# A change to a kernel

A Trainium2 kernel in raw Bass. Each change is traced through the code before it is run; then its result is given, and at the end why.

## The kernel

This version passes the check below. Parts that the changes do not touch are left out, as marked.

~~~python
from contextlib import ExitStack
import concourse.bass as bass
from concourse import mybir
ALU = mybir.AluOpType
ACT = mybir.ActivationFunctionType
AX = mybir.AxisListType.X
F32 = mybir.dt.float32
BF16 = mybir.dt.bfloat16
U32 = mybir.dt.uint32
P = 128
B, T, D = 16, 112, 256
S, SC, C = 375, 3, 125
# ... lines 13 to 77 left out
def l0_attention(nc, k, a, xd):
    with ExitStack() as ctx:
# ... lines 80 to 197 left out
        with nc.Block(no_gpsimd_drain=True) as block:
# ... lines 199 to 610 left out
            def _(dve):
# ... lines 612 to 671 left out
                def finish(b, g):
                    dve.wait_ge(o_full, b.b * NH + g + 1)
                    nc.vector.reciprocal(rden[:, g % 2, :], psO[:, :, DH]).then_inc(rden_done, 1)
                    dve.wait_ge(rden_done, b.b * NH + g + 1)
                    nc.vector.tensor_tensor(
                        attn[:, bass.ds(b.b, 1), g * QH * DH:(g + 1) * QH * DH].rearrange("p o (h d) -> p (o h) d", d=DH),
                        psO[:, :, 0:DH], rden[:, g % 2, :].unsqueeze(2).broadcast_to([T, QH, DH]), ALU.mult).then_inc(o_free, 1)
# ... lines 679 to 688 left out
                def emit(p, b, n, ws, x, l):
# ... lines 690 to 692 left out
                    for s in range(NJ):
# ... lines 694 to 703 left out
                        if row is not None and s % 2 == 1:
                            finish(row, g)
# ... lines 706 to 1362 left out
HB = B // 2
NB1 = (2 * HB * T - E1 - (2 * HB * T - E1) % P) // P + E1
MOST = -(-HB * T // P)
class Ready:
    def __init__(self, nc, k, ctx):
# ... lines 1368 to 1376 left out
        self.bexp = sb("bexp", [1, 2, NB1], mybir.dt.int32)
        self.trib = sb("trib", [T, 2, T], BF16)
        self.order, self.ones = sb("order", [T, E1], F32), sb("ones", [T, E1], F32)
        self.iota = sb("iota", [T, MOST + NB1], F32)
# ... lines 1381 to 1390 left out
        self.of, self.bexf = sb("of", [1, NB1, E1], F32), sb("bexf", [1, NB1], F32)
# ... lines 1392 to 1425 left out
def bases(nc, f, link, h):
# ... lines 1427 to 1432 left out
    link(ts(f.base[:], f.base[:], float(P), float(h * NB1 * P), ALU.mult, ALU.add))
# ... lines 1434 to 1440 left out
def block_experts(nc, f, link, h):
    link(nc.vector.tensor_tensor(f.of[:], f.iota[0:1, MOST:].unsqueeze(2).broadcast_to([1, NB1, E1]),
                                 f.incl[0:1].unsqueeze(1).broadcast_to([1, NB1, E1]), ALU.is_ge))
# ... lines 1444 to 1450 left out
def l1_attention(nc, k, a, yd, xd, f1, ahead):
    with ExitStack() as ctx:
# ... lines 1453 to 1495 left out
        iota_i = sb("iotai", [T, MOST + NB1], mybir.dt.int32)
# ... lines 1497 to 1528 left out
        with nc.Block(no_gpsimd_drain=True) as block:
# ... lines 1530 to 1555 left out
            def _(pool):
# ... lines 1557 to 1574 left out
                for i in range(FIRST, LAST):
# ... lines 1576 to 1591 left out
                    if i == 1:
                        nc.gpsimd.iota(iota_i[:, 0:MOST], pattern=[[P, MOST]], base=0, channel_multiplier=0).then_inc(iota_done, 1)
                        nc.gpsimd.iota(iota_i[:, MOST:], pattern=[[1, NB1]], base=0, channel_multiplier=0).then_inc(iota_done, 1)
# ... lines 1595 to 1905 left out
                    if i == RANK:
                        dve.wait_ge(rank_read, 1)
                        bases(nc, f1, link, 0)
                    if i == FIRST:
                        query_weights()
                    if i == -3:
                        value_weights()
                        x_low(0, X2, xt_hi, xt_lo)
                    if i == 0:
                        front(4)
                    if batch(i + 5) and i != -1:
                        front(i + 5)
                    if batch(i - 1):
                        b = i - 1
                        nc.vector.reciprocal(rden[:, b:b + 1], den[:, b:b + 1]).then_inc(rden_done, 1)
                        dve.wait_ge(y1_full, b + 1)
                        dve.wait_ge(rden_done, b + 1)
                        stt(k.xs[:, b, :], k.ps[:T, Y1, :D], rden[:, b:b + 1], k.xs[:, b, :], ALU.mult, ALU.add).then_inc(y1_used, 1)
                        dve.wait_ge(y1_used, b + 1)
                        nc.vector.bn_stats(stats3[:, b, :], k.xs[:, b, :]).then_inc(st3_done, 1)
                        dve.wait_ge(st3_done, b + 1)
                        nc.vector.bn_aggr(mv3[:, b, :], stats3[:, b, :]).then_inc(var3_done, 1)
                        if b % 2 == 1:
                            p = b // 2
                            dve.wait_ge(var3_done, b + 1)
                            ts(v3[:, two(p)], mv3[:, two(p), 1], LN_EPS, None, ALU.add).then_inc(v3_ready, 1)
                    if i % 2 == 0 and 0 < (i + 2) // 2 < NP:
                        x_low((i + 2) // 2, X2, xt_hi, xt_lo)
                    if i % 2 == 0 and pair((i - 4) // 2):
                        x_low((i - 4) // 2, X3, xt3_hi, xt3_lo)
                    if i == 2:
                        router()
                    if i == 4:
                        dve.wait_ge(iota_done, 2)
                        nc.vector.tensor_copy(f1.iota[:], iota_i[:]).then_inc(made, 1)
                        dve.wait_ge(tri_done, 2)
                        nc.vector.tensor_copy(f1.trib[:, 0, :], tri[:]).then_inc(made, 1)
                        nc.vector.memset(f1.trib[:, 1, :], 1.0).then_inc(made, 1)
                        nc.vector.memset(f1.Mb[:, HB, :], 0.0).then_inc(made, 1)
                        nc.vector.memset(f1.ones[:], 1.0).then_inc(made, 1)
                        for e in range(E1):
                            nc.vector.memset(f1.order[:, e:e + 1], float(E1 - e)).then_inc(made, 1)
                    if i == RANK:
                        places(nc, f1, link, 0).then_inc(pos_done, 1)
                    if i == RANK + 1:
                        block_experts(nc, f1, link, 0).then_inc(pos_done, 1)
                    if i == 8:
                        dve.wait_ge(vec_in, 64)
                        ts(f1.on[:], f1.on[:], k.tg_f[:T, 1:2], None, ALU.mult).then_inc(on_done, 1)
                dve.wait_ge(log_full, NP)
                nc.vector.tensor_copy(f1.logits[:, f1.half(1)], logits[:, f1.half(1), :]).then_inc(log_done, 1)
                dve.wait_ge(log_done, 2)
def l1_experts(nc, k, a, f1, xd, yd):
    with ExitStack() as ctx:
        sb = lambda name, shape, dt: k.sb("f1_" + name, shape, dt, ctx)
        sem = lambda name: k.sem("f1_" + name)
        w1, w2, ln, on = f1.w1, f1.w2, f1.ln, f1.on
        BLOCKS = 2 * NB1
        RING, AHEAD = 4, 6
        xg = sb("xg", [P, RING, D], F32)
        xgT = [sb(f"xgT{p}", [P, 2, KD, P], BF16) for p in ("hi", "lo")]
        stats, mv = sb("stats", [P, 2, 6], F32), sb("mv", [P, 2, 2], F32)
        std, rstd, shift, eps = (sb(n, [P, 2], F32) for n in ("std", "rstd", "shift", "eps"))
        warm = sb("warm", [P, 1], F32)
        z = sb("z", [P, 2, HID], F32)
        rf = sb("rf", [P, 2, HM, P], F32)
        rh, rl = sb("rh", [P, 2, HM, P], BF16), sb("rl", [P, 2, HM, P], BF16)
        yo = sb("yo", [P, 3, D], F32)
        yg = sb("yg", [T, 2, B, D], F32)
        acc = sb("acc", [T, B, D], F32)
        fstats, fmv = sb("fstats", [T, B, 6], F32), sb("fmv", [T, B, 2], F32)
        fstd, frstd = sb("fstd", [T, B], F32), sb("frstd", [T, B], F32)
        xg_in, y_st = [sem(f"xgin{i}") for i in range(RING)], [sem(f"yst{i}") for i in range(3)]
        yg_in = [sem(f"ygin{b}") for b in range(B)]
        (eps_set, x_full, x_hi, x_lo, up_full, st_done, var_done, std_done, rstd_done, shift_done, z_done, t_full, relu_done,
         r_hi, r_lo, y_full, y_out, exp_ready, exp_done, mb_done, rank_done, rank_read, pos_done, bexp_done, step,
         gates_done, beta_done, first_done, sum_done, fst_done, fvar_done, fstd_done, frstd_done, scale_done, x_done, stored, warmed) = (
            sem(s) for s in ("epsset", "xfull", "xhi", "xlo", "upfull", "st", "var", "std", "rstd", "shift", "z", "tfull",
                             "relu", "rhi", "rlo", "yfull", "yout", "expready", "exp", "mb", "rankdone", "rankread", "pos",
                             "bexp", "step", "gates", "beta", "first", "sum", "fst", "fvar", "fstd", "frstd", "scale",
                             "x", "stored", "warmed"))
        rank = k.ps[:T, 5, D:D + (HB + 1) * E1].rearrange("p (b e) -> p b e", e=E1)
        block_at = lambda n: n if 0 <= n < BLOCKS else None
        STEPS = range(-2, BLOCKS + 5)
        GATES, RANK, PLACE, SCATTER = 0, 1, 2, 3
        GATHER, COMBINE = NB1 + 4, NB1 + 6
        gathers_of = lambda n: (n - GATHER) // 2 if n >= GATHER and (n - GATHER) % 2 == 0 and (n - GATHER) // 2 < HB else None
        first_of = lambda n: (n - COMBINE) // 2 if n >= COMBINE and (n - COMBINE) % 2 == 0 and (n - COMBINE) // 2 < HB else None
        second_of = lambda n: first_of(n - 1)
        STORE = NB1 + 11
        with nc.Block(no_gpsimd_drain=True) as block:
            @block.sync
            def _(sp):
                def store(j):
                    sp.wait_ge(x_done, j + 1)
                    sp.dma_start(a["out"][j], k.xs[:, j, :]).then_inc(stored, 16)
                late = list(range(B))
                for b in range(BLOCKS + AHEAD):
                    if b < BLOCKS:
                        if b % NB1 == 0:
                            sp.wait_ge(k.dispatched, 16 * 2 * HB * (b // NB1 + 1))
                        if b >= RING:
                            sp.wait_ge(x_full, b - RING + 1)
                        sp.dma_start(xg[:, b % RING, :], xd[b * P:(b + 1) * P, :]).then_inc(xg_in[b % RING], 16)
                    d = b - AHEAD
                    if d >= 0:
                        sp.wait_ge(y_out, d + 1)
                        sp.dma_start(yd[d * P:(d + 1) * P, :], yo[:, d % 3, :]).then_inc(y_st[d % 3], 16)
                    if b >= STORE and (b - STORE) % 2 == 0:
                        store(late.pop(0))
                for j in late:
                    store(j)
                sp.wait_ge(stored, 16 * B)
            @block.tensor
            def _(pe):
                expert = {}
                def expert_of(s):
                    return pe.value_load(f1.bexp[0:1, s // NB1, s % NB1:s % NB1 + 1], min_val=0, max_val=E1 - 1)
                def turned(g):
                    pe.wait_ge(xg_in[g % RING], 16 * (g // RING + 1))
                    at_least(pe, x_lo, g - 1)
                    for t in range(KD):
                        last = nc.tensor.transpose(k.ps[:, 6 + g % 2, t * P:(t + 1) * P], xg[:, g % RING, t * P:(t + 1) * P], k.ident[:])
                    last.then_inc(x_full, 1)
                def up(s):
                    pe.wait_ge(x_lo, s + 1)
                    at_least(pe, z_done, s - 1)
                    e = expert[s]
                    three_products(nc, k.ps[:, s % 2, :], [(xgT[0][:, s % 2, t, :], xgT[1][:, s % 2, t, :]) for t in range(KD)],
                                   [tuple(w[:, bass.ds(e, 1), t, :].rearrange("p o n -> p (o n)") for w in w1)
                                    for t in range(KD)]).then_inc(up_full, 1)
                def turn_hidden(t):
                    pe.wait_ge(z_done, t + 1)
                    at_least(pe, relu_done, HM * (t - 1))
                    for m in range(HM):
                        last = nc.tensor.transpose(k.ps[:, 2 + t % 2, m * P:(m + 1) * P], z[:, t % 2, m * P:(m + 1) * P], k.ident[:])
                    last.then_inc(t_full, 1)
                def down(m):
                    pe.wait_ge(r_lo, m + 1)
                    at_least(pe, y_out, m - 1)
                    if m == 1:
                        pe.wait_ge(rank_read, 1)
                    e = expert.pop(m)
                    three_products(nc, k.ps[:, 4 + m % 2, 0:D], [(rh[:, m % 2, i, :], rl[:, m % 2, i, :]) for i in range(HM)],
                                   [tuple(w[:, bass.ds(e, 1), i, :].rearrange("p o n -> p (o n)") for w in w2)
                                    for i in range(HM)]).then_inc(y_full, 1)
                expert[0] = expert_of(0)
                for n in STEPS:
                    g, s, t, m = (block_at(n + d) for d in (2, 0, -1, -2))
                    if n == RANK:
                        pe.wait_ge(mb_done, 1)
                        rank_products(nc, f1, rank).then_inc(rank_done, 1)
                    if s is not None:
                        up(s)
                        if s + 1 < BLOCKS:
                            if s + 1 == NB1:
                                pe.wait_ge(bexp_done, 1)
                            expert[s + 1] = expert_of(s + 1)
                    if t is not None:
                        turn_hidden(t)
                    if g is not None:
                        turned(g)
                    if m is not None:
                        down(m)
            @block.scalar
            def _(act):
                act.wait_ge(eps_set, 1)
                def x_high(g):
                    act.wait_ge(x_full, g + 1)
                    at_least(act, up_full, g - 1)
                    nc.scalar.activation(xgT[0][:, g % 2], k.ps[:, 6 + g % 2, 0:KD * P].rearrange("p (t n) -> p t n", t=KD),
                                         ACT.Copy).then_inc(x_hi, 1)
                def deviation(s):
                    act.wait_ge(var_done, s + 1)
                    at_least(act, rstd_done, s - 1)
                    nc.scalar.activation(std[:, s % 2:s % 2 + 1], mv[:, s % 2, 1:2], ACT.Sqrt, bias=eps[:, 0:1]).then_inc(std_done, 1)
                def relu(t, e, chunks):
                    for i in chunks:
                        nc.scalar.activation(rf[:, t % 2, i, :], k.ps[:, 2 + t % 2, i * P:(i + 1) * P], ACT.Relu,
                                             bias=ln[:, 1, bass.ds(e, 1), i], scale=ln[:, 0, bass.ds(e, 1), i]).then_inc(relu_done, 1)
                def normed(s):
                    act.wait_ge(shift_done, s + 1)
                    at_least(act, t_full, s - 1)
                    nc.scalar.activation(z[:, s % 2, :], k.ps[:, s % 2, :], ACT.Identity, bias=shift[:, s % 2:s % 2 + 1],
                                         scale=rstd[:, s % 2:s % 2 + 1]).then_inc(z_done, 1)
                def first(j):
                    if j == 0:
                        act.wait_ge(gates_done, 1)
                    act.wait_ge(yg_in[j], 32)
                    nc.scalar.activation(acc[:, j, :], yg[:, 0, j, :], ACT.Copy, scale=f1.gate[:, 0, j:j + 1]).then_inc(first_done, 1)
                def last_deviation(j):
                    act.wait_ge(fvar_done, j + 1)
                    nc.scalar.activation(fstd[:, j:j + 1], fmv[:, j, 1:2], ACT.Sqrt, bias=eps[:T, 0:1]).then_inc(fstd_done, 1)
                act.wait_ge(exp_ready, 1)
                nc.scalar.activation(f1.EX[:], f1.L[:], ACT.Exp).then_inc(exp_done, 1)
                nc.scalar.activation(warm[:], eps[:, 0:1], ACT.Sqrt).then_inc(warmed, 1)
                for n in STEPS:
                    g, s, t = (block_at(n + d) for d in (2, 0, -1))
                    if t is not None:
                        if t == NB1:
                            act.wait_ge(bexp_done, 1)
                        e = act.value_load(f1.bexp[0:1, t // NB1, t % NB1:t % NB1 + 1], min_val=0, max_val=E1 - 1)
                        act.wait_ge(t_full, t + 1)
                        at_least(act, r_lo, t - 1)
                        relu(t, e, range(0, HM // 2))
                    if s is not None:
                        deviation(s)
                    if t is not None:
                        relu(t, e, range(HM // 2, HM))
                    if s is not None:
                        normed(s)
                    if g is not None:
                        x_high(g)
                    if first_of(n) is not None:
                        first(first_of(n))
                    if second_of(n) is not None:
                        last_deviation(second_of(n))
                for j in range(HB, B + 1):
                    if j < B:
                        first(j)
                    if j > HB:
                        last_deviation(j - 1)
            @block.gpsimd
            def _(pool):
                rows = [(i, b) for b in range(HB, B) for i in range(2)]
                def low(t):
                    pool.wait_ge(r_hi, t + 1)
                    at_least(pool, y_full, t - 1)
                    nc.gpsimd.tensor_tensor(rl[:, t % 2], rf[:, t % 2], rh[:, t % 2], ALU.subtract).then_inc(r_lo, 1)
                def scatter(i, b):
                    nc.gpsimd.indirect_dma_start(
                        out=xd, out_offset=bass.IndirectOffsetOnAxis(f1.pos[:, i, b:b + 1], 0),
                        in_=k.xn[:, b, :], in_offset=None, bounds_check=NBLK * P - 1, oob_is_err=True).then_inc(k.dispatched, 16)
                def gather(j):
                    written = NB1 if j < HB else BLOCKS
                    for i in range(2):
                        nc.gpsimd.indirect_dma_start(
                            out=yg[:, i, j, :], out_offset=None, in_=yd[0:written * P, :],
                            in_offset=bass.IndirectOffsetOnAxis(f1.pos[:, i, j:j + 1], 0),
                            bounds_check=written * P - 1, oob_is_err=True).then_inc(yg_in[j], 16)
                def add_beta(j):
                    nc.gpsimd.tensor_tensor(k.xs[:, j, :], k.xs[:, j, :], on[:, 1, :], ALU.add).then_inc(beta_done, 1)
                plain = list(range(B))
                for n in STEPS:
                    t = block_at(n - 1)
                    if t is not None:
                        low(t)
                    if n == SCATTER:
                        pool.wait_ge(pos_done, 1)
                    if n >= SCATTER and rows:
                        scatter(*rows.pop(0))
                        scatter(*rows.pop(0))
                    elif plain and n >= 1:
                        add_beta(plain.pop(0))
                    if gathers_of(n) is not None:
                        j = gathers_of(n)
                        if j == 0:
                            for i in range(3):
                                pool.wait_ge(y_st[i], 16 * len(range(i, NB1, 3)))
                        gather(j)
                for i in range(3):
                    pool.wait_ge(y_st[i], 16 * len(range(i, BLOCKS, 3)))
                for j in range(HB, B):
                    gather(j)
            @block.vector
            def _(dve):
                link = linker(dve, step)
                tt, ts, stt = nc.vector.tensor_tensor, nc.vector.tensor_scalar, nc.vector.scalar_tensor_tensor
                nc.vector.memset(eps[:], LN_EPS).then_inc(eps_set, 1)
                def x_low(g):
                    dve.wait_ge(x_hi, g + 1)
                    tt(xgT[1][:, g % 2], k.ps[:, 6 + g % 2, 0:KD * P].rearrange("p (t n) -> p t n", t=KD), xgT[0][:, g % 2],
                       ALU.subtract).then_inc(x_lo, 1)
                def moments(s):
                    dve.wait_ge(up_full, s + 1)
                    nc.vector.bn_stats(stats[:, s % 2, :], k.ps[:, s % 2, :]).then_inc(st_done, 1)
# ... lines 2182 to 2187 stand in the diff
                    dve.wait_ge(rstd_done, s + 1)
                    stt(shift[:, s % 2:s % 2 + 1], mv[:, s % 2, 0:1], -1.0, rstd[:, s % 2:s % 2 + 1],
                        ALU.mult, ALU.mult).then_inc(shift_done, 1)
                def high(t):
                    dve.wait_ge(relu_done, HM * t + HM)
                    at_least(dve, y_full, t - 1)
                    nc.vector.tensor_copy(rh[:, t % 2], rf[:, t % 2]).then_inc(r_hi, 1)
                def out(m):
                    dve.wait_ge(y_full, m + 1)
                    if m >= 3:
                        dve.wait_ge(y_st[m % 3], 16 * (m // 3))
                    nc.vector.tensor_copy(yo[:, m % 3, :], k.ps[:, 4 + m % 2, 0:D]).then_inc(y_out, 1)
                def combine(j):
# ... lines 2201 to 2206 stand in the diff
                    nc.vector.bn_aggr(fmv[:, j, :], fstats[:, j, :]).then_inc(fvar_done, 1)
# ... lines 2208 to 2213 stand in the diff
                    dve.wait_ge(scale_done, j + 1)
                    dve.wait_ge(beta_done, j + 1)
                    stt(k.xs[:, j, :], acc[:, j, :], frstd[:, j:j + 1], k.xs[:, j, :], ALU.mult, ALU.add).then_inc(x_done, 1)
                shifted_logits(nc, k, f1, link, 1, f1.logits[:, f1.half(1)]).then_inc(exp_ready, 1)
                dve.wait_ge(exp_ready, 1)
                pick_first(nc, f1, link, 1)
                pick_second(nc, f1, link, 1).then_inc(mb_done, 1)
                for n in STEPS:
                    g, s, t, m = (block_at(n + d) for d in (2, 0, -1, -2))
                    if n == RANK:
                        dve.wait_ge(rank_done, 1)
# ... lines 2225 to 2230 stand in the diff
                        out(m)
                    if g is not None:
                        x_low(g)
                    if n == GATES:
                        dve.wait_ge(exp_done, 1)
                        gates(nc, f1, link).then_inc(gates_done, 1)
                        dve.wait_ge(gates_done, 1)
                    if n == PLACE:
                        dve.wait_ge(rank_read, 1)
                        bases(nc, f1, link, 1)
# ... lines 2241 to 2254 stand in the diff
        @block.sync
        def _(sp):
            sp.dma_start(out.rearrange("b t d -> t b d"), k.xs[:]).then_inc(stored, 16)
            sp.wait_ge(stored, 16)
def build(nc, a, out, stages=4):
    a = dict(a, out=out)
    with ExitStack() as ctx:
        k = Core(nc, ctx)
        xd = nc.dram_tensor("f0_xd", (NBLK * P, D), F32, kind="Internal").ap()
        yd = nc.dram_tensor("f0_yd", (NBLK * P, D), F32, kind="Internal").ap()
        l0_attention(nc, k, a, xd)
        k.release()
        ahead = Ahead(nc, k, ctx)
        if stages >= 2:
            l0_experts(nc, k, a, xd, yd, k.filled, ahead)
            k.release()
        if stages >= 3:
            ahead.features(k, ctx, "a1_cT")
            f1 = Ready(nc, k, ctx)
            l1_attention(nc, k, a, yd, xd, f1, ahead)
            k.release()
        if stages >= 4:
            y1 = nc.dram_tensor("f1_yd", (2 * NB1 * P, D), F32, kind="Internal").ap()
            l1_experts(nc, k, a, f1, xd, y1)
        else:
            store(nc, k, out)
def kernel(**inputs):
    import numpy as np
    import concourse.bacc as bacc
    from concourse import mybir as m
    from concourse.bass_utils import run_bass_kernel_spmd
    keep = np.ascontiguousarray
    by_feature = lambda v: keep(np.reshape(v, (KD, P)).T)
    of = {n: np.asarray(v) for n, v in inputs.items()}
    a = {"x": of["x"], "ctx": of["ctx_1024"], "ctxT": np.transpose(of["ctx_1024"], (0, 2, 1)),
         "g_xattn": of["g_xattn"], "g_ffn": of["g_ffn"], "L1_Wk": of["L1_xattn_Wk"]}
    for n in ("Wq", "Wk", "Wv"):
        a["L0_" + n] = np.reshape(np.transpose(of["L0_xattn_" + n], (1, 0, 2)), (D, D))
    a["L0_Wo"] = of["L0_xattn_Wo"]
    for n in ("Wq", "Wv"):
        a["L1_" + n] = of["L1_xattn_" + n]
    a["L1_Wo"] = of["L1_xattn_Wo"].T
    for layer in ("L0", "L1"):
        for n in ("bq", "bk", "bv"):
            a[f"{layer}_{n}"] = by_feature(of[f"{layer}_xattn_{n}"])
        a[f"{layer}_bo"] = of[f"{layer}_xattn_bo"]
    for n in ("router_w", "w1", "w2", "w1_s", "w2_s"):
        a["F0_" + n] = of["L0_ffn_" + n]
    for n in ("rms_w", "rms_w_s"):
        v = of["L0_ffn_" + n]
        a["F0_" + n] = np.transpose(np.reshape(v, (v.shape[0], KD, P)), (2, 0, 1))
    for n in ("w1", "w2", "on_g", "on_b"):
        a["F1_" + n] = of["L1_ffn_" + n]
    a["F1_router_w"] = of["L1_ffn_router_w"].T
    for n in ("rn_g", "rn_b"):
        a["F1_" + n] = by_feature(of["L1_ffn_" + n])
    for n in ("ln_g", "ln_b"):
        a["F1_" + n] = np.transpose(np.reshape(of["L1_ffn_" + n], (E1, HM, P)), (2, 0, 1))
    a = {n: keep(v) for n, v in a.items()}
    nc = bacc.Bacc("TRN2", target_bir_lowering=False, num_devices=1)
    args = {n: nc.dram_tensor(n, v.shape, m.dt.from_np(v.dtype), kind="ExternalInput").ap() for n, v in a.items()}
    out = nc.dram_tensor("out", (B, T, D), m.dt.float32, kind="ExternalOutput").ap()
    build(nc, args, out)
    return run_bass_kernel_spmd(nc, [a], core_ids=[0]).results[0]["out"]
~~~

## The check

Each version is built for the chip and then run in the instruction-level simulator with its race detector on. The run must end, and the outputs must be finite and agree with the reference within bounds. A version can fail by a data race, a semaphore race, a deadlock, NaN or inf, wrong values, a read of memory that it has not written, or a refusal by the build. The simulator fills memory that was never written with NaN and refuses most reads of bytes that still belong to an earlier tile.

## Change 1, to the kernel above

~~~diff
--- before.py
+++ after.py
@@ -2182,6 +2182,7 @@
                     at_least(dve, std_done, s - 1)
                     dve.wait_ge(st_done, s + 1)
                     nc.vector.bn_aggr(mv[:, s % 2, :], stats[:, s % 2, :]).then_inc(var_done, 1)
+                def shifted(s):
                     dve.wait_ge(std_done, s + 1)
                     at_least(dve, z_done, s - 1)
                     nc.vector.reciprocal(rstd[:, s % 2:s % 2 + 1], std[:, s % 2:s % 2 + 1]).then_inc(rstd_done, 1)
@@ -2201,6 +2202,7 @@
                     dve.wait_ge(yg_in[j], 32)
                     dve.wait_ge(first_done, j + 1)
                     stt(acc[:, j, :], yg[:, 1, j, :], f1.gate[:, 1, j:j + 1], acc[:, j, :], ALU.mult, ALU.add).then_inc(sum_done, 1)
+                def sum_moments(j):
                     dve.wait_ge(sum_done, j + 1)
                     nc.vector.bn_stats(fstats[:, j, :], acc[:, j, :]).then_inc(fst_done, 1)
                     dve.wait_ge(fst_done, j + 1)
@@ -2208,6 +2210,7 @@
                 def finish(j):
                     dve.wait_ge(fvar_done, j + 1)
                     stt(acc[:, j, :], acc[:, j, :], fmv[:, j, 0:1], on[:, 0, :], ALU.subtract, ALU.mult).then_inc(scale_done, 1)
+                def add_normed(j):
                     dve.wait_ge(fstd_done, j + 1)
                     nc.vector.reciprocal(frstd[:, j:j + 1], fstd[:, j:j + 1]).then_inc(frstd_done, 1)
                     dve.wait_ge(frstd_done, j + 1)
@@ -2225,6 +2228,12 @@
                         nc.vector.tensor_copy(f1.rank[:], rank).then_inc(rank_read, 1)
                     if s is not None:
                         moments(s)
+                    if first_of(n) is not None:
+                        combine(first_of(n))
+                    if second_of(n) is not None:
+                        finish(second_of(n))
+                    if s is not None:
+                        shifted(s)
                     if t is not None:
                         high(t)
                     if m is not None:
@@ -2241,14 +2250,16 @@
                         places(nc, f1, link, 1).then_inc(pos_done, 1)
                         block_experts(nc, f1, link, 1).then_inc(bexp_done, 1)
                     if first_of(n) is not None:
-                        combine(first_of(n))
+                        sum_moments(first_of(n))
                     if second_of(n) is not None:
-                        finish(second_of(n))
+                        add_normed(second_of(n))
                 for j in range(HB, B + 1):
                     if j < B:
                         combine(j)
+                        sum_moments(j)
                     if j > HB:
                         finish(j - 1)
+                        add_normed(j - 1)
 def store(nc, k, out):
     stored = k.sem("stored")
     with nc.Block(no_gpsimd_drain=True) as block:
~~~

### Trace

1. Hunks in order.
   - Hunk 1 cuts `moments(s)` after `bn_aggr` (`var_done`). The rest becomes `shifted(s)`, touching `std`, `rstd`, `shift`, `std_done`, `z_done`, `rstd_done`, `shift_done`.
   - Hunk 2 cuts `combine(j)` after the `stt` into `acc` (`sum_done`). `sum_moments(j)` keeps `fstats`, `fmv`, `fst_done`, `fvar_done`.
   - Hunk 3 cuts `finish(j)` after the `stt` that increments `scale_done`. `add_normed(j)` keeps `frstd`, `k.xs`, `fstd_done`, `beta_done`, `x_done`.
   - Hunk 4 puts `combine(first_of(n))`, `finish(second_of(n))` and `shifted(s)` right after `moments(s)` in the VectorE loop.
   - Hunk 5 leaves `sum_moments` and `add_normed` at the end of the step, and calls both halves in the tail loop.

2. Early trips. At n = 0, s = 0 and `first_of(0)` is None because 0 < `COMBINE`. `moments(0)` is followed at once by `shifted(0)`, which is the old instruction order. ScalarE runs `deviation(0)` after `var_done` 1, VectorE gets `std_done` 1, then `shift_done` 1 releases `normed(0)`. Every trip up to `COMBINE` - 1 keeps that order, so nothing new happens there.

3. Names. `shifted` uses `s` as its parameter, and `sum_moments` and `add_normed` use `j`; buffers come from the enclosing scope. Each is defined before the step loop. No operand or shape changes, so legality is untouched.

4. Size of `NB1`. `HB` = 16 // 2 = 8 and 2 * 8 * 112 = 1792 = 14 * 128. The formula subtracts `E1`, rounds down to a multiple of 128, divides and adds `E1`. The value of `E1` is in left-out lines, but the kernel picks a first and second expert, so `E1` is at least 2. For any `E1` from 1 to 128 the result is 13 + `E1`, hence at least 15. `BLOCKS` = 2 * `NB1`, and `COMBINE` = `NB1 + 6`.

5. First trip with a combine: n = `NB1` + 6, j = 0. Is a block s still alive there? `block_at(n)` is not None when `NB1` + 6 < 2 * `NB1`, that is when `NB1` > 6. It is at least 15, so s = `NB1` + 6 is a real block. With `E1` = 4, for instance, `NB1` = 17, n = s = 23 and `BLOCKS` = 34.

6. What does VectorE wait for in that trip? After `moments(s)` it enters `combine(0)`: `dve.wait_ge(yg_in[j], 32)` and then `dve.wait_ge(first_done, j + 1)`, so it needs `first_done` = 1. `shifted(s)` comes only after that in the same program.

7. Who raises `first_done`? Only ScalarE's `first(j)`: `nc.scalar.activation(acc[:, j, :], ...).then_inc(first_done, 1)`. For j = 0 it is called in the step loop by `if first_of(n) is not None: first(first_of(n))`, at the same n. In that step it follows `deviation(s)`, the second `relu` half, `normed(s)` and `x_high(g)`. The tail loop starts at j = `HB` = 8, so it offers no earlier call.

8. Can ScalarE reach `first(0)`? `normed(s)` opens with `act.wait_ge(shift_done, s + 1)`. The only increment of `shift_done` is the `stt` into `shift`, now inside `shifted(s)`. Entering the step, `shifted` has run for blocks 0 to s - 1, so `shift_done` is s and the wait asks for s + 1. The wait sits in ScalarE's in-order program, so `first(0)` cannot overtake it; the Trainium skill states that ScalarE and VectorE queues are strict FIFO ("PSUM — Partial Sum Buffer").

9. Could the earlier half of the step release it? `deviation(s)` needs `var_done` s + 1, which `moments(s)` supplies, so `std_done` reaches s + 1. That satisfies a wait of `shifted(s)`, but VectorE is still held at `first_done` 1 and never arrives there. The gather does not break this: even with `yg_in[0]` at 32, `first_done` stays 0. The cycle is VectorE `combine(0)` → ScalarE `first(0)` → ScalarE `normed(s)` → VectorE `shifted(s)` → `combine(0)`.

10. The old order escaped it because the whole of `moments(s)`, `shift_done` included, preceded `combine` in the step.

11. `finish(second_of(n))` first appears at n = `COMBINE` + 1. It waits on `fvar_done` j + 1, which `sum_moments(j)` raised at the end of the preceding step, so by itself this order is consistent. `add_normed(j)` waits `fstd_done`, raised by `last_deviation` after `normed(s)`; `shifted(s)` precedes it, so it would hold. `acc` is read by `sum_moments` before `finish` overwrites it, with `fst_done` waited between.

12. Weighing. The cycle at n = `NB1` + 6 closes on every schedule and precedes any final store of `out` that depends on it. No race is introduced in earlier trips. The forecast is a hang, with VectorE stopped at `first_done` and ScalarE at `shift_done`.

Verdict before the run: it deadlocks (chance of passing: 2 in 100).

### Result

The version deadlocked.

~~~text
DeadlockException: Deadlock detected!
simulate(): machine quiescent with 6 timeline(s) still parked — deadlock:
  Core 0: DVE waits for ACT, ACT waits for DVE.
  The program has branches, so an instruction said to be still to come may never run.
  Core 0: DVE is stuck at I-20881 (TensorScalarPtr, kernel.py:2204): f1_first (Sem158) is 0 and must be >= 1. ACT I-19291 (Activation, kernel.py:2095) would add 1, but comes 5 instructions after I-19284, where ACT is stuck; 15 more instructions would add to it.
  Core 0: ACT is stuck at I-19284 (EventSemaphore, just before kernel.py:2089): f1_shift (Sem140) is 23 and must be >= 24. DVE I-20886 (TensorScalarPtr, kernel.py:2190) would add 1, but comes 3 instructions after I-20881, where DVE is stuck; 10 more instructions would add to it.
  Core 0: PL is stuck at I-20270 (EventSemaphore, just before kernel.py:2134): f1_rhi (Sem144) is 22 and must be >= 23. DVE I-20889 (TensorCopy, kernel.py:2195) would add 1, but comes 5 instructions after I-20881, where DVE is stuck; 11 more instructions would add to it.
  Core 0: SP is stuck at I-14789 (DMACopy, kernel.py:2013): f1_yout (Sem147) is 21 and must be >= 22. DVE I-20892 (TensorCopy, kernel.py:2200) would add 1, but comes 7 instructions after I-20881, where DVE is stuck; 12 more instructions would add to it.
  Core 0: PE is stuck at I-16778 (EventSemaphore, just before kernel.py:2041): f1_z (Sem141) is 23 and must be >= 24. ACT I-19285 (Activation, kernel.py:2089) would add 1, but comes 1 instruction after I-19284, where ACT is stuck; 10 more instructions would add to it.
~~~

## Trying a fix

Steps 6 to 9 found it: DVE at line 2204 wants f1_first 1, has 0; ACT before line 2089 wants f1_shift 24, has 23. `first(0)` must precede `normed(23)`; moving it on ScalarE keeps VectorE's new order. PL, SP and PE wait behind the pair.

~~~diff
--- before.py
+++ after.py
@@ -2113,10 +2113,10 @@
                     if t is not None:
                         relu(t, e, range(HM // 2, HM))
+                    if first_of(n) is not None:
+                        first(first_of(n))
                     if s is not None:
                         normed(s)
                     if g is not None:
                         x_high(g)
-                    if first_of(n) is not None:
-                        first(first_of(n))
                     if second_of(n) is not None:
                         last_deviation(second_of(n))
~~~

`first(j)` then waits only for `gates_done` and `yg_in[j]`. Its gather is issued two Pool steps earlier and needs no `shift_done` of the current block, so `combine(j)` gets its count and `shifted(s)` frees `normed(s)`. `last_deviation` uses `fvar_done` of the preceding step and may stay late. The new risk is a gather that depends on the current step through a left-out line; none shows in the printed waits, and no buffer is shared anew. Chance of passing: 93 in 100.

The patched version passed the check.

The pass confirms that moving `first(j)` ahead of `normed(s)` cures the cycle and that `finish` works in its new place and `add_normed` in its old one; the patched version was not run on a chip. VectorE's new order stays whole. In exchange `normed(s)` and `x_high(g)` now stand behind `yg_in[j]` in ScalarE's program.

## Why change 1 failed

The deciding rule, that each engine passes its own waits in program order, follows from the code and the message. Before the change these lines were protected because `moments(s)` issued its `shift_done` increment ahead of `combine`, so `normed` and then `first` could proceed. A chip would hang too: the Trainium skill's page "Debugging Trainium Hangs" names an unsatisfiable set of semaphore waits as a cause.

The trace in hindsight. The forecast was right. Steps 6 to 9 decided it.

Step 4 left the value of `E1` open; the printed 24 gives s = 23, so `NB1` = 17 and `E1` = 4, which is step 5's example. What step 9 says of the gather is borne out: VectorE had passed `yg_in[0]` and stood at `first_done`. What step 11 says of `finish` and `add_normed` could not be seen in the deadlocked run; the patched version keeps that order on VectorE and passes.

To carry over. When a consumer's wait is moved ahead of a producer's increment on one engine, list what the engine that answers, and any engine it waits for, must pass before it can answer, in each step where the new order applies; a wait there for a count that only the held-back increment can complete is a cycle.
